# A change to a kernel

A Trainium2 kernel in raw Bass. Each change is traced through the code before it is run; then its result is given, and at the end why.

## The inputs

From the reference program:

~~~python
kernel_name = 'mk_adj_preln_d4_adj_r2_ff6ac5'
~~~

The reference program's inputs, by name, type and shape:

~~~text
x: float32 [8, 1024, 128]
adj: int32 [1024, 1024]
L0_gnn_Wq: float32 [128, 128]
L0_gnn_bq: float32 [128]
L0_gnn_Wk: float32 [128, 128]
L0_gnn_bk: float32 [128]
L0_gnn_Wv: float32 [128, 128]
L0_gnn_bv: float32 [128]
L0_gnn_Wo: float32 [128, 128]
L0_gnn_bo: float32 [128]
L0_gnn_gamma: float32 [128]
L0_gnn_beta: float32 [128]
L1_gnn_W: float32 [128, 128]
L1_gnn_a: float32 [256, 1]
L2_gnn_W: float32 [128, 128]
L2_gnn_a: float32 [256, 1]
L3_gnn_mlp1_w: float32 [128, 256]
L3_gnn_mlp1_b: float32 [256]
L3_gnn_mlp2_w: float32 [256, 128]
L3_gnn_mlp2_b: float32 [128]
L3_gnn_W_fc: float32 [256, 256]
L3_gnn_a_fc: float32 [512, 1]
L3_gnn_W_hand: float32 [128, 128]
L3_gnn_a_hand: float32 [256, 1]
~~~

## The kernel

This version passes the check below. Parts that the changes do not touch are left out, as marked.

~~~python
import math
from contextlib import ExitStack
import concourse.bass as bass
from concourse import mybir
F32 = mybir.dt.float32
F32R = mybir.dt.float32r
BF16 = mybir.dt.bfloat16
I32 = mybir.dt.int32
ALU = mybir.AluOpType
ACT = mybir.ActivationFunctionType
AX_X = mybir.AxisListType.X
P = 128
# ... lines 13 to 16 left out
def nth(b, per, k):
    return b * per + k
# ... lines 19 to 27 left out
    def wait_apart(self, eng, sem, value):
        eng.wait_ge(sem, value)
        eng.sem_inc(self.passed, 1)
# ... lines 31 to 37 left out
def pipelined(eng, batches, step, lead):
    looped = batches - lead
    assert looped % 2 == 0 and looped >= 2
    with eng.Fori(0, looped // 2) as pair:
        for s in (0, 1):
            step(pair * 2 + s, s, pair, lead)
    for b in range(looped, batches):
        step(b, b % 2, b // 2, batches - 1 - b)
def masks_phase(nc, adj, clip_high, edge_bias, ident, NT, N):
    with ExitStack() as ctx:
        ph = Phase(nc, ctx, "high" if clip_high is not None else "bias")
# ... lines 49 to 99 left out
class Norm:
    def __init__(self, ph, NT, F, buffers=2):
        self.ph, self.NT, self.F = ph, NT, F
# ... lines 103 to 117 left out
        self.y_made = ph.sem("ln_y_made")
    def vector(self, dve, b, s, turn):
        self.statistics(dve, b, s, turn)
        self.scale(dve, b, s)
    def statistics(self, dve, b, s, turn):
        NT = self.NT
        dve.wait_ge(self.x_here[s], nth(turn, 16, 16))
        for t in range(NT):
            dve.bn_stats(self.stats[:, t, :], self.x[:, s, t, :]).then_inc(self.stats_made, 1)
        self.ph.wait_apart(dve, self.stats_made, nth(b, NT, NT))
        for t in range(NT):
            dve.bn_aggr(self.mv[:, t, :], self.stats[:, t, :]).then_inc(self.mv_made, 1)
        dve.wait_ge(self.mv_made, nth(b, NT, NT))
        dve.tensor_scalar(self.var_eps[:], self.mv[:, :, 1], LN_EPS, None, ALU.add).then_inc(self.eps_added, 1)
    def scale(self, dve, b, s):
        NT = self.NT
        dve.wait_ge(self.rstd_made, nth(b, 1, 1))
        for t in range(NT):
            dve.tensor_scalar(self.y[:, t, :], self.x[:, s, t, :], self.mv[:, t, 0:1], self.rstd[:, t:t + 1],
                              ALU.subtract, ALU.mult).then_inc(self.y_made, 1)
# ... lines 138 to 144 left out
    def gpsimd(self, pool, b):
        pool.wait_ge(self.eps_added, nth(b, 1, 1))
        pool.tensor_tensor(self.rstd[:], self.var_eps[:], self.minus_half[:], ALU.pow).then_inc(self.rstd_made, 1)
def gat_phase(nc, tag, B, N, F, edge_bias, ident, W, a, x_in, x_out, kind, resid=None, hT_in=None):
    NT = N // P
    HB = NT // 2
# ... lines 151 to 153 left out
    with ExitStack() as ctx:
        ph = Phase(nc, ctx, tag)
# ... lines 156 to 160 left out
        ln = Norm(ph, NT, F, buffers=1)
# ... lines 162 to 182 left out
        v = ph.sb("v", [P, 2, HB, F])
        vneg = ph.sb("vneg", [P, 2, HB, F])
        vexp = ph.sb("vexp", [P, 2, HB, F])
        res = ph.sb("res", [P, 2, HB, F])
# ... lines 187 to 190 left out
        acc = ph.ps("acc", [P, 2, HB, F])
# ... lines 192 to 209 left out
        prT_made = ph.sem("prT_made")
        weighed = ph.sem("weighed")
        rden_made = ph.sem("rden_made")
        v_made = ph.sem("v_made")
# ... lines 214 to 221 left out
        JOBS = 5 if normed else 4
# ... lines 223 to 228 left out
        def _(sp):
# ... lines 230 to 232 left out
            def load(b, s):
                sp.dma_start(x[:, s, :, :], rows(x_in, b)).then_inc(x_here[s], 16)
                if not normed:
                    sp.dma_start(rs[:, s, :, :], rows(resid, b)).then_inc(rs_here[s], 16)
            def load_input(b):
                first = isinstance(b, int) and b == 0
                if normed:
                    if not first:
                        ph.wait_apart(sp, ln.y_made, nth(b, NT, 0))
                    sp.dma_start(ln.x[:, 0, :, :], rows(x_in, b)).then_inc(ln.x_here[0], 16)
                else:
                    if not first:
                        ph.wait_apart(sp, work_full, nth(b, JOBS, 0))
                    sp.dma_start(hT[:], hT_in[b]).then_inc(hT_here, 16)
            load_input(0)
            load(0, 0)
            load_input(1)
            load(1, 1)
            load_input(2)
            def step(b, s, pair, left):
                for k in range(2):
                    ph.wait_apart(sp, res_made, nth(b, 2, k + 1))
                    sp.dma_start(rows(x_out, b)[:, k * HB:(k + 1) * HB, :], res[:, k, :, :]).then_inc(stored[k], 16)
                    if k == 0 and left >= 3:
                        load_input(b + 3)
                if left >= 2:
                    load(b + 2, s)
            pipelined(sp, B, step, 4)
            for k in range(2):
                sp.wait_ge(stored[k], 16 * B + 16)
        @block.gpsimd
        def _(pool):
            pool.sem_inc(weighed, 2)
            pool.sem_inc(prT_made, 2)
            pool.sem_inc(v_made, NT)
# ... lines 268 to 272 left out
            if normed:
# ... lines 274 to 276 left out
                def step(b, s, pair, left):
                    if left >= 2:
                        ln.gpsimd(pool, b + 2)
                pipelined(pool, B, step, 2)
        @block.vector
        def _(dve):
# ... lines 283 to 320 left out
            def divide(b, s, k):
                if k == 0:
                    dve.wait_ge(pr_made, nth(b, NT, NT))
                    dve.reciprocal(rden[:], den[:, s, :]).then_inc(rden_made, 1)
                    dve.wait_ge(rden_made, nth(b, 1, 1) + 1)
                dve.wait_ge(weighed, nth(b, NT, (k + 1) * HB) + 2)
                dve.wait_ge(stored[k], nth(b, 16, 16))
                for q in range(HB):
                    t = k * HB + q
                    dve.tensor_scalar(v[:, k, q, :], acc[:, k, q, :], rden[:, t:t + 1], None,
                                      ALU.mult).then_inc(v_made, 1)
                dve.wait_ge(v_made, nth(b, NT, (k + 1) * HB) + NT)
                if kind != "plain":
                    dve.tensor_scalar(vneg[:, k, :, :], v[:, k, :, :], 0.0, None, ALU.min).then_inc(vneg_made, 1)
            def post(b, s, half, k):
                xs = x[:, s, k * HB:(k + 1) * HB, :]
                if k == 0:
                    dve.wait_ge(x_here[s], nth(half, 16, 16))
# ... lines 339 to 349 left out
                if k == 0:
                    dve.wait_ge(rs_here[s], nth(half, 16, 16))
                dve.scalar_tensor_tensor(out=vneg[:, k, :, :], in0=v[:, k, :, :], scalar=-1.0,
                                         in1=rs[:, s, k * HB:(k + 1) * HB, :], op0=ALU.add,
# ... lines 354 to 357 left out
            def norm(b):
                if not isinstance(b, int) or b > 0:
                    dve.wait_ge(work_full, nth(b, JOBS, 1 - JOBS))
                ln.scale(dve, b, 0)
            if normed:
                ln.statistics(dve, 0, 0, 0)
                norm(0)
                ln.statistics(dve, 1, 0, 1)
                norm(1)
# ... lines 367 to 373 left out
            def step(b, s, pair, left):
                if left >= 2 and normed:
                    ln.statistics(dve, b + 2, 0, b + 2)
                if left >= 1:
                    for t in range(1, 3):
                        t_tile(b + 1, t)
                if left >= 2 and normed:
                    norm(b + 2)
                if left >= 1:
                    for t in range(3, NT):
                        t_tile(b + 1, t)
                divide(b, s, 0)
                if left >= 2:
                    maxima(b + 2, 0, 3)
                post(b, s, pair, 0)
                if left >= 2:
# ... lines 390 to 392 left out
                divide(b, s, 1)
                post(b, s, pair, 1)
            pipelined(dve, B, step, 2)
        @block.scalar
        def _(act):
            whole = work[:].rearrange("p a n -> p (a n)")
            def take_hT(b):
                if normed:
                    act.wait_ge(work_full, nth(b, JOBS, 1))
                    act.activation(hT[:], whole, ACT.Relu).then_inc(hT_made, 1)
            def take_s2(b):
                act.wait_ge(work_full, nth(b, JOBS, JOBS - 3))
# ... lines 405 to 407 left out
                act.activation(s2row4[:], whole, ACT.Copy, scale=4.0).then_inc(s2_made, 1)
            def take_H(b, s):
                for i, (t0, n) in enumerate(H_JOBS):
                    act.wait_ge(work_full, nth(b, JOBS, JOBS - 2 + i))
                    act.activation(H[:, s, t0:t0 + n, :],
                                   work[:, i % 2, 0:n * FE].rearrange("p (t f) -> p t f", t=n),
                                   ACT.Copy).then_inc(H_made, 1)
            def exps(b, s, t):
# ... lines 416 to 422 left out
                act.activation(pr[:, t, :], t_buf[:, t % TB, :], ACT.Exp, bias=shift[:, t:t + 1], scale=SLOPE,
                               accum_out=den[:, s, t:t + 1]).then_inc(pr_made, 1)
            def evac(b, t):
                act.wait_ge(turn_done, nth(b, NT, t + 1))
                act.wait_ge(weighed, nth(b, NT, t + 1))
                act.activation(prT[:, t % 2, :, :].rearrange("p a n -> p (a n)"), turned[:, t % 2, :],
                               ACT.Copy).then_inc(prT_made, 1)
# ... lines 430 to 441 left out
            take_hT(0)
            take_s2(0)
            take_H(0, 0)
            for t in range(NT):
                exps(0, 0, t)
            take_hT(1)
            take_s2(1)
            take_H(1, 1)
            evac(0, 0)
            evac(0, 1)
            def step(b, s, pair, left):
                for what in ORDER.split():
# ... lines 454 to 456 left out
                    elif what[0] == "n" and left >= 1:
# ... lines 458 to 460 left out
                    elif what[0] == "x" and left >= 1:
                        exps(b + 1, 1 - s, n)
                    elif what == "h" and left >= 2:
                        take_hT(b + 2)
                    elif what == "s" and left >= 2:
                        take_s2(b + 2)
                    elif what == "H" and left >= 2:
                        take_H(b + 2, s)
            pipelined(act, B, step, 2)
        @block.tensor
        def _(pe):
# ... lines 472 to 476 left out
            def turn_y(b):
                if normed:
                    pe.wait_ge(ln.y_made, nth(b, NT, NT))
# ... lines 480 to 505 left out
            def turn(b, t):
                pe.wait_ge(pr_made, nth(b, NT, t + 1))
                pe.wait_ge(prT_made, nth(b, NT, t + 1))
# ... lines 509 to 511 left out
            def weigh(b, s, t):
                k, q = t // HB, t % HB
                pe.wait_ge(prT_made, nth(b, NT, t + 1) + 2)
                if q == 0:
                    pe.wait_ge(v_made, nth(b, NT, (k + 1) * HB))
                for j in range(NT):
                    last = pe.matmul(acc[:, k, q, :], prT[:, t % 2, j, :], H[:, s, j, 0:F], start=(j == 0),
                                     stop=(j == NT - 1))
                last.then_inc(weighed, 1)
# ... lines 521 to 524 left out
            def step(b, s, pair, left):
                turn(b, 0)
                for t in range(NT):
                    if t + 1 < NT:
                        turn(b, t + 1)
                    if left >= 2 and t == 3:
                        turn_y(b + 2)
                    if left >= 2 and t == 4:
                        s2_product(b + 2)
                    weigh(b, s, t)
                if left >= 2:
                    H_products(b + 2)
            pipelined(pe, B, step, 2)
def fc_phase(nc, tag, B, N, F, ident, mlp1_w, mlp1_b, W, a, mlp2_w, mlp2_b, x_in, hT_out, h_out):
    NT = N // P
    HB = NT // 2
    W2 = 2 * F
    with ExitStack() as ctx:
        ph = Phase(nc, ctx, tag)
        ln = Norm(ph, NT, F)
        w1 = ph.sb("w1", [P, W2])
        b1 = ph.sb("b1", [P, 2])
        w_in = ph.sb("w_in", [P, 2, W2])
        wT = ph.sb("wT", [P, 2, W2])
        a_in = ph.sb("a_in", [P, 2, 2])
        wx = ph.sb("wx", [P, 2, W2 + 1])
        wa1 = ph.sb("wa1", [P, 2, 1])
        wa1_wide = ph.sb("wa1_wide", [P, 2, P])
        w2 = ph.sb("w2", [P, 2, F])
        b2 = ph.sb("b2", [P, 1])
        minus1 = ph.sb("minus1", [P, 1])
        hT = ph.sb("hT", [P, N])
        o1T = ph.sb("o1T", [P, 2, 2, N])
        H = ph.sb("H", [P, 2, NT, W2 + 2])
        f2max = ph.sb("f2max", [P, 1])
        G = ph.sb("G", [P, 1])
        mG8 = ph.sb("mG8", [P, 1])
        mG2 = ph.sb("mG2", [P, 1])
        E = ph.sb("E", [P, NT])
        D = ph.sb("D", [P, NT])
        F_raw = ph.sb("F_raw", [P, N])
        F_row = ph.sb("F_row", [P, N])
        prT = ph.sb("prT", [P, 2, NT, N])
        rden = ph.sb("rden", [P, NT])
        v = ph.sb("v", [P, 2, HB, W2])
        vexp = ph.sb("vexp", [P, 2, HB, W2])
        g = ph.sb("g", [P, 2, HB, W2])
        g2T = ph.sb("g2T", [P, 2, N])
        o2T = ph.sb("o2T", [P, 2, 512])
        o2 = ph.sb("o2", [P, 2, HB, F])
        work = ph.ps("work", [P, 2, 512])
        acc = ph.ps("acc", [P, 2, 512])
        gT_ps = ph.ps("gT_ps", [P, 2, 512])
        m2_ps = ph.ps("m2_ps", [P, 512])
        nat_ps = ph.ps("nat_ps", [P, HB, F])
        w_here = ph.sem("w_here")
        w_turned = ph.sem("w_turned")
        wT_made = ph.sem("wT_made")
        wa_done = ph.sem("wa_done")
        wa_copied = ph.sem("wa_copied")
        wext_made = ph.sem("wext_made")
        ones_made = ph.sem("ones_made")
        work_full = ph.sem("work_full")
        hT_made = ph.sem("hT_made")
        o1_made = ph.sem("o1_made")
        H_made = ph.sem("H_made")
        f2max_made = ph.sem("f2max_made")
        G_made = ph.sem("G_made")
        mG_made = ph.sem("mG_made")
        ED_made = ph.sem("ED_made")
        F_made = ph.sem("F_made")
        F_cut = ph.sem("F_cut")
        prT_made = ph.sem("prT_made")
        acc_done = ph.sem("acc_done")
        rden_made = ph.sem("rden_made")
        v_made = ph.sem("v_made")
        vneg_made = ph.sem("vneg_made")
        exp1_made = ph.sem("exp1_made")
        exp2_made = ph.sem("exp2_made")
        g_made = ph.sem("g_made")
        gT_done = ph.sem("gT_done")
        g2T_made = ph.sem("g2T_made")
        m2_done = ph.sem("m2_done")
        o2T_made = ph.sem("o2T_made")
        nat_done = ph.sem("nat_done")
        o2_made = ph.sem("o2_made")
        o2T_stored = [ph.sem("o2T_stored0"), ph.sem("o2T_stored1")]
# ... lines 612 to 617 stand in the diff
        def _(sp):
            def load(b, s):
                sp.dma_start(ln.x[:, s, :, :], rows(x_in, b)).then_inc(ln.x_here[s], 16)
            load(0, 0)
            sp.dma_start(w_in[:], W.rearrange("(c p) n -> p c n", p=P)).then_inc(w_here, 16)
            for k in range(2):
                for c in range(2):
                    sp.dma_start(a_in[:, c, k:k + 1], a[k * W2 + c * P:k * W2 + (c + 1) * P, :]).then_inc(w_here, 16)
            sp.dma_start(w1[:], mlp1_w).then_inc(w_here, 16)
            for c in range(2):
                sp.dma_start(b1[:, c:c + 1], mlp1_b[c * P:(c + 1) * P].rearrange("(p o) -> p o", o=1)).then_inc(w_here, 16)
# ... lines 629 to 644 stand in the diff
        @block.gpsimd
        def _(pool):
            for s_, n in ((g2T_made, 2), (v_made, 2), (gT_done, 2), (m2_done, 2), (o2T_made, 1), (nat_done, 2),
                          (o2_made, 1), (o2T_stored[0], 16), (o2T_stored[1], 16), (o2_stored[0], 16),
                          (o2_stored[1], 16)):
                pool.sem_inc(s_, n)
            pool.memset(minus1[:], -1.0).then_inc(ones_made, 1)
            for s_ in range(2):
                pool.memset(H[:, s_, :, W2 + 1:W2 + 2], 1.0).then_inc(ones_made, 1)
            ln.gpsimd_consts(pool)
            def reduce_G(b):
                ph.wait_apart(pool, f2max_made, nth(b, 1, 1))
                pool.partition_all_reduce(G[:], f2max[:], P, bass.bass_isa.ReduceOp.max).then_inc(G_made, 1)
            ln.gpsimd(pool, 0)
# ... lines 659 to 668 stand in the diff
            dve.wait_ge(w_here, 16 * 10)
            dve.wait_ge(w_turned, 1)
            dve.tensor_copy(wT[:].rearrange("p c (e m) -> p c e m", e=2),
                            work[:, 0, :].rearrange("p (c e m) -> p c e m", c=2, e=2)).then_inc(wT_made, 1)
            dve.tensor_copy(wx[:, :, 1:W2 + 1], w_in[:]).then_inc(wext_made, 1)
            dve.wait_ge(wa_done, 1)
            for c in range(2):
                dve.tensor_copy(wa1[:, c, :], work[:, 1, 2 * c:2 * c + 1]).then_inc(wa_copied, 1)
                dve.tensor_copy(wx[:, c, 0:1], work[:, 1, 2 * c + 1:2 * c + 2]).then_inc(wext_made, 1)
# ... lines 678 to 687 stand in the diff
                    dve.wait_ge(G_made, nth(b, 1, 0))
                dve.tensor_reduce(f2max[:], H[:, s, :, 0], AX_X, ALU.max).then_inc(f2max_made, 1)
            def minus_G(b):
                dve.wait_ge(G_made, nth(b, 1, 1))
                if not isinstance(b, int) or b > 0:
                    dve.wait_ge(F_made, nth(b, 1, 0))
                dve.tensor_scalar(mG8[:], G[:], -(1.0 - SLOPE), None, ALU.mult).then_inc(mG_made, 1)
                dve.tensor_scalar(mG2[:], G[:], -SLOPE, None, ALU.mult).then_inc(mG_made, 1)
            def cut_F(b):
                dve.wait_ge(F_made, nth(b, 1, 1))
                if not isinstance(b, int) or b > 0:
                    dve.wait_ge(prT_made, nth(b, NT, 0))
                dve.tensor_scalar(F_row[:], F_raw[:], 1.0, None, ALU.min).then_inc(F_cut, 1)
                dve.wait_ge(F_cut, nth(b, 1, 1))
                dve.wait_ge(ED_made, nth(b, 2, 2))
            def probs(b, s, j0, j1):
                for j in range(j0, j1):
                    dve.tensor_scalar(prT[:, s, j, :], F_row[:], E[:, j:j + 1], D[:, j:j + 1], ALU.max,
                                      ALU.mult).then_inc(prT_made, 1)
            def divide(b, t):
                dve.wait_ge(acc_done, nth(b, NT, t + 1))
                dve.reciprocal(rden[:, t:t + 1], acc[:, t % 2, W2:W2 + 1]).then_inc(rden_made, 1)
                dve.wait_ge(rden_made, nth(b, NT, t + 1))
                dve.tensor_scalar(v[:, t // HB, t % HB, :], acc[:, t % 2, 0:W2], rden[:, t:t + 1], None,
                                  ALU.mult).then_inc(v_made, 1)
            def negative(b, k):
                dve.wait_ge(v_made, nth(b, NT, (k + 1) * HB) + 2)
                dve.tensor_scalar(vexp[:, k, :, :], v[:, k, :, :], 0.0, None, ALU.min).then_inc(vneg_made, 1)
            def positive(b, k):
                dve.wait_ge(exp2_made, nth(b, 2, k + 1))
                dve.wait_ge(gT_done, nth(b, 2, k + 1))
                dve.scalar_tensor_tensor(out=g[:, k, :, :], in0=v[:, k, :, :], scalar=0.0, in1=vexp[:, k, :, :],
                                         op0=ALU.max, op1=ALU.add).then_inc(g_made, 1)
            def add_o1(b, s, k):
                dve.wait_ge(gT_done, nth(b, 2, k + 1) + 2)
                dve.wait_ge(m2_done, nth(b, 2, k + 1))
# ... lines 724 to 760 stand in the diff
            two = lambda ap: ap.rearrange("p a n -> p (a n)")
            def take_hT(b):
                act.wait_ge(work_full, nth(b, JOBS, 1))
                act.activation(hT[:], two(work[:]), ACT.Relu).then_inc(hT_made, 1)
            def take_o1(b, s, c):
                act.wait_ge(work_full, nth(b, JOBS, 2 + c))
                if c == 0 and (not isinstance(b, int) or b > 0):
                    act.wait_ge(g2T_made, nth(b, 2, 0))
                act.activation(o1T[:, s, c, :], two(work[:]), ACT.Relu, bias=b1[:, c:c + 1]).then_inc(o1_made, 1)
            def take_H(b, s, i):
                act.wait_ge(work_full, nth(b, JOBS, 4 + i))
                act.activation(H[:, s, 2 * i:2 * i + 2, 0:W2 + 1], work[:, :, 0:W2 + 1], ACT.Copy).then_inc(H_made, 1)
            def exp_f2(b, s):
                act.wait_ge(mG_made, nth(b, 2, 2))
                if not isinstance(b, int) or b > 0:
                    act.wait_ge(prT_made, nth(b, NT, 0))
                act.activation(E[:], H[:, s, :, 0], ACT.Exp, bias=mG8[:], scale=1.0 - SLOPE).then_inc(ED_made, 1)
                act.activation(D[:], H[:, s, :, 0], ACT.Exp, bias=mG2[:], scale=SLOPE).then_inc(ED_made, 1)
            def exp_f1(b):
                act.wait_ge(work_full, nth(b, JOBS, 8))
                if not isinstance(b, int) or b > 0:
                    act.wait_ge(F_cut, nth(b, 1, 0))
                act.activation(F_raw[:], two(work[:]), ACT.Exp, bias=mG8[:], scale=-(1.0 - SLOPE)).then_inc(F_made, 1)
            def elu_exps(b, k):
                act.wait_ge(vneg_made, nth(b, 2, k + 1))
                act.activation(vexp[:, k, :, :], vexp[:, k, :, :], ACT.Exp).then_inc(exp1_made, 1)
                act.wait_ge(exp1_made, nth(b, 2, k + 1))
                act.activation(vexp[:, k, :, :], vexp[:, k, :, :], ACT.Exp, bias=minus1[:]).then_inc(exp2_made, 1)
            def take_o2T(b, k):
                act.wait_ge(m2_done, nth(b, 2, k + 1) + 2)
                act.wait_ge(o2T_stored[k], nth(b, 16, 16))
                act.wait_ge(nat_done, nth(b, 2, k + 1))
                act.activation(o2T[:, k, :], m2_ps[:], ACT.Relu, bias=b2[:]).then_inc(o2T_made, 1)
            def take_o2(b, k):
                act.wait_ge(nat_done, nth(b, 2, k + 1) + 2)
                act.wait_ge(o2_stored[k], nth(b, 16, 16))
                act.activation(o2[:, k, :, :], nat_ps[:], ACT.Copy).then_inc(o2_made, 1)
            act.wait_ge(w_here, 16 * 10)
            act.wait_ge(ones_made, 3)
            take_hT(0)
            take_o1(0, 0, 0)
            take_o1(0, 0, 1)
            for i in range(4):
# ... lines 804 to 829 stand in the diff
            pe.wait_ge(w_here, 16 * 10)
            for e in range(2):
                for c in range(2):
                    last = pe.transpose(work[:, 0, (2 * e + c) * P:(2 * e + c + 1) * P], w_in[:, c, e * P:(e + 1) * P],
                                        ident[:])
            last.then_inc(w_turned, 1)
            pe.wait_ge(wT_made, 1)
            for c in range(2):
                for e in range(2):
                    last = pe.matmul(work[:, 1, 2 * c:2 * c + 2], wT[:, e, c * P:(c + 1) * P], a_in[:, e, :],
                                     start=(e == 0), stop=(e == 1))
            last.then_inc(wa_done, 1)
            pe.wait_ge(wext_made, 5)
            pe.wait_ge(ones_made, 3)
            def job(b, s, n):
                if n == 0:
                    pe.wait_ge(ln.y_made, nth(b, NT, NT))
                    if not isinstance(b, int) or b > 0:
                        pe.wait_ge(F_made, nth(b, 1, 0))
                    for t in range(NT):
                        last = pe.transpose(work[:, t // 4, (t % 4) * P:(t % 4 + 1) * P], ln.y[:, t, :], ident[:])
                elif n in (1, 2):
                    pe.wait_ge(hT_made, nth(b, 1, 1))
                    if n == 2:
                        pe.wait_ge(o1_made, nth(b, 2, 1))
                    c = n - 1
                    for k in range(2):
                        last = pe.matmul(work[:, k, :], w1[:, c * P:(c + 1) * P], hT[:, k * 512:(k + 1) * 512],
                                         start=True, stop=True)
                elif n < 7:
                    i = n - 3
                    if i == 0:
                        pe.wait_ge(o1_made, nth(b, 2, 2))
                    else:
                        pe.wait_ge(H_made, nth(b, 4, i))
                    for q in range(2):
                        t = 2 * i + q
                        for c in range(2):
                            last = pe.matmul(work[:, q, 0:W2 + 1], o1T[:, s, c, t * P:(t + 1) * P], wx[:, c, :],
                                             start=(c == 0), stop=(c == 1))
                else:
                    pe.wait_ge(H_made, nth(b, 4, 4))
                    for k in range(2):
                        for c in range(2):
# ... lines 874 to 887 stand in the diff
                for q in range(HB):
                    for c in range(2):
                        last = pe.transpose(gT_ps[:, c, q * P:(q + 1) * P], g[:, k, q, c * P:(c + 1) * P], ident[:])
                last.then_inc(gT_done, 1)
            def mlp2(b, k):
                pe.wait_ge(g2T_made, nth(b, 2, k + 1) + 2)
                pe.wait_ge(o2T_made, nth(b, 2, k) + 1)
                for c in range(2):
                    last = pe.matmul(m2_ps[:], w2[:, c, :], g2T[:, c, k * 512:(k + 1) * 512], start=(c == 0),
                                     stop=(c == 1))
                last.then_inc(m2_done, 1)
            def turn_o2(b, k):
                pe.wait_ge(o2T_made, nth(b, 2, k + 1) + 1)
                pe.wait_ge(o2_made, nth(b, 2, k) + 1)
                for q in range(HB):
                    last = pe.transpose(nat_ps[:, q, :], o2T[:, k, q * P:(q + 1) * P], ident[:])
# ... lines 904 to 925 stand in the diff
            10: [("k", 0)], 11: [("k", 1)]}
    FINISH = {3: [("R", 3), ("R", 0)], **{u: [("R", u)] for u in (2, *range(4, 16))}}
    FINISH_TAIL = {1: [("R", 1)]}
    LATE_TAIL = {0: [("O", 0), ("O", 1)]}
    R_ORDER = [1, 2, 3, 0] + list(range(4, 16))
    def __init__(self, B):
        self.B = B
    def does(self, b):
        if not isinstance(b, int):
            return True, True, True
        return b + 1 < self.B, 1 <= b <= self.B, b >= 2
    def at(self, b, u):
        prep, finish, _ = self.does(b)
        return (self.PREP.get(u, []) if prep else []) + (self.FINISH.get(u, []) if finish else [])
    def tail(self, b, u):
        _, finish, late = self.does(b)
        return (self.LATE_TAIL.get(u, []) if late else []) + (self.FINISH_TAIL.get(u, []) if finish else [])
    def order(self, b):
        return [j for u in range(16) for j in self.at(b, u) + self.tail(b, u)]
    def half_before(self, b):
        if isinstance(b, int) and (b <= 2 or b >= self.B - 1):
            return sum(len(self.order(i)) for i in range(-1, b)) // 2
        full = len(self.order(2)) // 2
        return (b - 2) * full + self.half_before(2)
    def index(self, b, job):
        return self.order(b).index(job)
    def bank(self, b, job):
        return self.index(b, job) % 2
    def count(self, b, job):
        return self.half_before(b) * 2 + (self.index(b, job) + 1)
    def uses(self, b, job):
        return self.half_before(b) + (self.index(b, job) // 2 + 1)
def attention_phase(nc, tag, B, N, F, heads, clip_high, ident, Wq, bq, Wk, bk, Wv, bv, Wo, bo, gamma, beta, x_in,
                    h_scratch, x_out):
    NT = N // P
    D = F // heads
    HALF = 512
    UN = 2 * NT
    SCALE = 1.0 / math.sqrt(D)
    jobs = Jobs(B)
    with ExitStack() as ctx:
        ph = Phase(nc, ctx, tag)
        ln = Norm(ph, NT, F, buffers=1)
        wT = ph.sb("wT", [P, 4, F])
        bias_q = ph.sb("bias_q", [P, 1])
        bias_k = ph.sb("bias_k", [P, 1])
        rows_in = ph.sb("rows_in", [P, 4, F])
        hot = ph.sb("hot", [P, 3 * UN])
        pick = ph.sb("pick", [P, UN, P], F32R)
        hT = ph.sb("hT", [P, N])
        hi = ph.sb("hi", [P, N], F32R)
        lo = ph.sb("lo", [P, N], F32R)
        qs = ph.sb("qs", [P, 2, heads, N], F32R)
        ks = ph.sb("ks", [P, 2, heads, N], F32R)
        vn = ph.sb("vn", [P, 2, NT, F])
        wt = ph.sb("wt", [P, 2, heads, HALF])
        ctxu = ph.sb("ctxu", [P, UN + 1, HALF])
        rec_hi = ph.sb("rec_hi", [P, HALF], F32R)
        rec_lo = ph.sb("rec_lo", [P, HALF], F32R)
        part = ph.sb("part", [P, 2, HALF])
        rec = hT[:, 0:HALF]
        total = ph.sb("total", [P, 2, HALF])
        z = ph.sb("z", [P, NT, F])
        w_in = z[:, 0:4, :]
        z_stats = ph.sb("z_stats", [P, NT, 6])
        z_mv = ph.sb("z_mv", [P, NT, 2])
        z_eps = ph.sb("z_eps", [P, NT])
        z_rstd = ph.sb("z_rstd", [P, NT])
        z_nmr = ph.sb("z_nmr", [P, NT])
        xe = ph.sb("xe", [P, NT, F])
        scores = ph.ps("scores", [P, heads, HALF])
        ctx_ps = ph.ps("ctx_ps", [P, HALF])
        sums = ph.ps("sums", [P, HALF])
        work = ph.ps("work", [P, 2, HALF])
        w_here = ph.sem("w_here")
        w_turned = ph.sem("w_turned")
        wT_made = ph.sem("wT_made")
        consts_zeroed = ph.sem("consts_zeroed")
# ... lines 1004 to 1043 left out
        def run_slots(eng, slot):
            for b in range(2):
                slot(b, b % 2, *jobs.does(b))
            with eng.Fori(0, (B - 4) // 2) as pair:
                for s in range(2):
                    slot(pair * 2 + (2 + s), s, True, True, True)
            for b in range(B - 2, B + 2):
                slot(b, b % 2, *jobs.does(b))
        def ahead(b):
            return not isinstance(b, int) or b + 2 < B
# ... lines 1054 to 1056 left out
        def _(sp):
            def load(b):
                sp.dma_start(ln.x[:, 0, :, :], rows(x_in, b)).then_inc(ln.x_here[0], 16)
            def store_h(b):
                ph.wait_apart(sp, ln.y_made, nth(b, NT, NT))
# ... lines 1062 to 1071 left out
            load(0)
# ... lines 1073 to 1079 left out
            load(1)
            stack(-1, 0, "q")
            stack(-1, 0, "k")
            def slot(b, s, prep, finish, late):
                if prep:
                    store_h(b + 1)
                    if ahead(b):
                        load(b + 2)
# ... lines 1088 to 1100 left out
            sp.wait_ge(stored, 16 * B)
# ... lines 1102 to 1149 left out
        def _(dve):
# ... lines 1151 to 1172 left out
            def do_job(job, b, s):
                kind, k = job
                if kind == "turn":
                    return
                bank = jobs.bank(b, job)
# ... lines 1178 to 1186 left out
                dve.wait_ge(work_full, jobs.count(b, job))
# ... lines 1188 to 1217 left out
            ln.statistics(dve, 0, 0, 0)
# ... lines 1219 to 1222 left out
            ln.statistics(dve, 1, 0, 1)
# ... lines 1224 to 1226 left out
            def slot(b, s, prep, finish, late):
                for u in range(UN):
# ... lines 1229 to 1234 left out
                    if isinstance(b, int) and b >= B:
# ... lines 1236 to 1244 left out
                    if u == 13 and ahead(b):
                        ln.statistics(dve, b + 2, 0, b + 2)
# ... lines 1247 to 1252 left out
        def _(act):
            def exps(b, u, p):
# ... lines 1255 to 1257 left out
                act.activation(wt[:, u % 2, 2 * p:2 * p + 2, :], scores[:, 2 * p:2 * p + 2, :], ACT.Exp,
                               scale=SCALE).then_inc(exp_made, 1)
# ... lines 1260 to 1266 left out
            def normalise(b):
# ... lines 1268 to 1271 left out
                for t in range(NT):
                    act.activation(ln.y[:, t, :], ln.x[:, 0, t, :], ACT.Relu, bias=ln.nmr[:, t:t + 1],
                                   scale=ln.rstd[:, t:t + 1]).then_inc(ln.y_made, 1)
            def normalise_z(b):
                act.wait_ge(z_nmr_made, nth(b, 1, 1))
                for t in range(NT):
                    act.activation(z[:, t, :], z[:, t, :], ACT.Identity, bias=z_nmr[:, t:t + 1],
                                   scale=z_rstd[:, t:t + 1]).then_inc(z_normed, 1)
            def do_job(job, b):
                kind, k = job
# ... lines 1282 to 1284 left out
                bank = jobs.bank(b, job)
                act.wait_ge(work_full, jobs.count(b, job))
# ... lines 1287 to 1306 left out
            def slot(b, s, prep, finish, late):
                attend = not isinstance(b, int) or b < B
# ... lines 1309 to 1328 left out
        def _(pe):
# ... lines 1330 to 1361 left out
            def do_job(job, b):
                kind, k = job
                cols = slice(k * HALF, (k + 1) * HALF)
                i, bank = jobs.index(b, job), jobs.bank(b, job)
# ... lines 1366 to 1368 left out
                if kind == "turn":
                    if k == 0:
                        pe.wait_ge(ln.y_made, nth(b + 1, NT, NT))
# ... lines 1372 to 1399 left out
            def slot(b, s, prep, finish, late):
                attend = not isinstance(b, int) or b < B
# ... lines 1402 to 1413 left out
def program(nc, x, adj, L0, L1, L2, L3, out):
    B, N, F = x.shape
    NT = N // P
    x1 = nc.dram_tensor("x1", (B, N, F), F32).ap()
    x2 = nc.dram_tensor("x2", (B, N, F), F32).ap()
    x3 = nc.dram_tensor("x3", (B, N, F), F32).ap()
    h0 = nc.dram_tensor("h0", (B, N, F), F32).ap()
    o2 = nc.dram_tensor("o2", (B, N, F), F32).ap()
    o2T = nc.dram_tensor("o2T", (B, F, N), F32).ap()
    mlp1_w, mlp1_b, mlp2_w, mlp2_b, W_fc, a_fc, W_hand, a_hand = L3
    with ExitStack() as ctx:
        ident = ctx.enter_context(nc.sbuf_tensor("ident", [P, P], F32))
        with ExitStack() as first:
            clip_high = first.enter_context(nc.sbuf_tensor("clip_high", [P, NT, N], F32))
            masks_phase(nc, adj, clip_high, None, ident, NT, N)
            attention_phase(nc, "att", B, N, F, HEADS, clip_high, ident, *L0, x, h0, x1)
        edge_bias = ctx.enter_context(nc.sbuf_tensor("edge_bias", [P, NT, N], BF16))
        masks_phase(nc, adj, None, edge_bias, ident, NT, N)
        gat_phase(nc, "gat1", B, N, F, edge_bias, ident, *L1, x1, x2, "elu")
        gat_phase(nc, "gat2", B, N, F, edge_bias, ident, *L2, x2, x3, "plain")
        fc_phase(nc, "fc", B, N, F, ident, mlp1_w, mlp1_b, W_fc, a_fc, mlp2_w, mlp2_b, x3, o2T, o2)
        gat_phase(nc, "hand", B, N, F, edge_bias, ident, W_hand, a_hand, x3, out, "hand", o2, o2T)
# ... lines 1436 to 1456 left out
~~~

## The check

Each version is built for the chip and then run in the instruction-level simulator with its race detector on. The run must end, and the outputs must be finite and agree with the reference within bounds. A version can fail by a data race, a semaphore race, a deadlock, NaN or inf, wrong values, a read of memory that it has not written, or a refusal by the build. The simulator fills memory that was never written with NaN and refuses most reads of bytes that still belong to an earlier tile.

## Change 1, to the kernel above

~~~diff
--- before.py
+++ after.py
@@ -612,6 +612,7 @@
         o2_stored = [ph.sem("o2_stored0"), ph.sem("o2_stored1")]
         block = ctx.enter_context(nc.Block())
         JOBS = 8
+        TURN_AT = 7
         def rows(dram, b):
             return dram[b].rearrange("(t p) f -> p t f", p=P)
         @block.sync
@@ -629,16 +630,18 @@
             sp.dma_start(w2[:], mlp2_w.rearrange("(c p) n -> p c n", p=P)).then_inc(w_here, 16)
             sp.dma_start(b2[:], mlp2_b.rearrange("(p o) -> p o", o=1)).then_inc(w_here, 16)
             load(1, 1)
+            sp.wait_ge(ln.y_made, nth(0, NT, NT))
+            load(2, 0)
             def step(b, s, pair, left):
-                if left >= 2:
-                    ph.wait_apart(sp, ln.y_made, nth(b, NT, NT))
-                    load(b + 2, s)
+                if left >= 3:
+                    ph.wait_apart(sp, ln.y_made, nth(b + 1, NT, NT))
+                    load(b + 3, 1 - s)
                 for k in range(2):
                     ph.wait_apart(sp, o2T_made, nth(b, 2, k + 1) + 1)
                     sp.dma_start(hT_out[b][:, k * 512:(k + 1) * 512], o2T[:, k, :]).then_inc(o2T_stored[k], 16)
                     ph.wait_apart(sp, o2_made, nth(b, 2, k + 1) + 1)
                     sp.dma_start(rows(h_out, b)[:, k * HB:(k + 1) * HB, :], o2[:, k, :, :]).then_inc(o2_stored[k], 16)
-            pipelined(sp, B, step, 2)
+            pipelined(sp, B, step, 4)
             for k in range(2):
                 sp.wait_ge(o2T_stored[k], 16 * B + 16)
                 sp.wait_ge(o2_stored[k], 16 * B + 16)
@@ -659,10 +662,10 @@
             ln.gpsimd(pool, 1)
             reduce_G(0)
             def step(b, s, pair, left):
+                if left >= 2:
+                    ln.gpsimd(pool, b + 2)
                 if left >= 1:
                     reduce_G(b + 1)
-                if left >= 2:
-                    ln.gpsimd(pool, b + 2)
             pipelined(pool, B, step, 2)
         @block.vector
         def _(dve):
@@ -678,10 +681,10 @@
             dve.wait_ge(wa_copied, 2)
             for c in range(2):
                 dve.tensor_copy(wa1_wide[:, c, :], wa1[:, c, :].broadcast_to([P, P])).then_inc(wext_made, 1)
-            def norm(b, s, half):
+            def norm(b, s):
                 if not isinstance(b, int) or b > 0:
                     dve.wait_ge(work_full, nth(b, JOBS, 1 - JOBS))
-                ln.vector(dve, b, s, half)
+                ln.scale(dve, b, s)
             def top_f2(b, s):
                 dve.wait_ge(H_made, nth(b, 4, 4))
                 if not isinstance(b, int) or b > 0:
@@ -724,37 +727,45 @@
                 dve.scalar_tensor_tensor(out=g2T[:, :, k * 512:(k + 1) * 512], in0=gT_ps[:], scalar=-1.0,
                                          in1=o1T[:, s, :, k * 512:(k + 1) * 512], op0=ALU.add,
                                          op1=ALU.add).then_inc(g2T_made, 1)
-            norm(0, 0, 0)
-            norm(1, 1, 0)
+            for b in range(2):
+                ln.statistics(dve, b, b, 0)
+                norm(b, b)
             top_f2(0, 0)
             minus_G(0)
             cut_F(0)
             probs(0, 0, 0, NT)
+            divide(0, 0)
+            divide(0, 1)
             def step(b, s, pair, left):
-                more = left >= 1
-                for t in range(HB):
-                    divide(b, t)
+                more, n, o = left >= 1, b + 1, 1 - s
+                divide(b, 2)
+                if left >= 2:
+                    ln.statistics(dve, b + 2, s, pair + 1)
+                divide(b, 3)
                 negative(b, 0)
+                if left >= 2:
+                    norm(b + 2, s)
                 divide(b, 4)
                 positive(b, 0)
+                if more:
+                    top_f2(n, o)
                 divide(b, 5)
-                if more:
-                    top_f2(b + 1, 1 - s)
-                divide(b, 6)
                 add_o1(b, s, 0)
                 if more:
-                    minus_G(b + 1)
+                    minus_G(n)
+                    cut_F(n)
+                    probs(n, o, 0, HB)
+                divide(b, 6)
+                if more:
+                    probs(n, o, HB, NT)
                 divide(b, 7)
                 negative(b, 1)
                 if more:
-                    cut_F(b + 1)
-                    probs(b + 1, 1 - s, 0, HB)
+                    divide(n, 0)
                 positive(b, 1)
+                add_o1(b, s, 1)
                 if more:
-                    probs(b + 1, 1 - s, HB, NT)
-                add_o1(b, s, 1)
-                if left >= 2:
-                    norm(b + 2, s, pair + 1)
+                    divide(n, 1)
             pipelined(dve, B, step, 2)
         @block.scalar
         def _(act):
@@ -804,26 +815,29 @@
                 take_H(0, 0, i)
             exp_f2(0, 0)
             exp_f1(0)
+            take_hT(1)
+            take_o1(1, 1, 0)
             def step(b, s, pair, left):
                 more, n, o = left >= 1, b + 1, 1 - s
                 if more:
-                    take_hT(n)
-                    take_o1(n, o, 0)
                     take_o1(n, o, 1)
                     take_H(n, o, 0)
                     take_H(n, o, 1)
+                    take_H(n, o, 2)
                 elu_exps(b, 0)
                 if more:
-                    take_H(n, o, 2)
                     take_H(n, o, 3)
                     exp_f2(n, o)
+                    exp_f1(n)
                 take_o2T(b, 0)
-                if more:
-                    exp_f1(n)
                 take_o2(b, 0)
                 elu_exps(b, 1)
                 take_o2T(b, 1)
+                if left >= 2:
+                    take_hT(b + 2)
                 take_o2(b, 1)
+                if left >= 2:
+                    take_o1(b + 2, s, 0)
             pipelined(act, B, step, 2)
         @block.tensor
         def _(pe):
@@ -874,14 +888,16 @@
                             last = pe.matmul(work[:, k, :], wa1_wide[:, c, :], o1T[:, s, c, k * 512:(k + 1) * 512],
                                              start=(c == 0), stop=(c == 1))
                 last.then_inc(work_full, 1)
-            def weigh(b, s, t):
-                if t == 0:
-                    pe.wait_ge(prT_made, nth(b, NT, NT))
-                pe.wait_ge(v_made, nth(b, NT, t + 1))
-                for j in range(NT):
+            def weigh(b, s, t, half):
+                if half == 0:
+                    pe.wait_ge(v_made, nth(b, NT, t + 1))
+                for j in range(half * HB, (half + 1) * HB):
+                    if t == 0:
+                        pe.wait_ge(prT_made, nth(b, NT, j + 1))
                     last = pe.matmul(acc[:, t % 2, 0:W2 + 1], prT[:, s, j, t * P:(t + 1) * P],
                                      H[:, s, j, 1:W2 + 2], start=(j == 0), stop=(j == NT - 1))
-                last.then_inc(acc_done, 1)
+                if half == 1:
+                    last.then_inc(acc_done, 1)
             def turn_g(b, k):
                 pe.wait_ge(g_made, nth(b, 2, k + 1))
                 pe.wait_ge(g2T_made, nth(b, 2, k) + 2)
@@ -904,22 +920,36 @@
                 last.then_inc(nat_done, 1)
             for n in range(JOBS):
                 job(0, 0, n)
+            for t in range(2):
+                for half in range(2):
+                    weigh(0, 0, t, half)
+            job(1, 1, 0)
+            job(1, 1, 1)
             def step(b, s, pair, left):
                 more = left >= 1
-                if more:
-                    job(b + 1, 1 - s, 0)
-                for t in range(NT):
-                    weigh(b, s, t)
-                    if more and t + 1 < JOBS:
-                        job(b + 1, 1 - s, t + 1)
-                    if t == 5:
+                for i in range(2 * (NT - 2)):
+                    weigh(b, s, 2 + i // 2, i % 2)
+                    if more and i + 2 < JOBS:
+                        job(b + 1, 1 - s, i + 2)
+                    if i == TURN_AT:
                         turn_g(b, 0)
-                    if t == 6:
+                    if i == TURN_AT + 3:
                         mlp2(b, 0)
                 turn_o2(b, 0)
+                if more:
+                    weigh(b + 1, 1 - s, 0, 0)
+                    weigh(b + 1, 1 - s, 0, 1)
                 turn_g(b, 1)
+                if more:
+                    weigh(b + 1, 1 - s, 1, 0)
                 mlp2(b, 1)
+                if more:
+                    weigh(b + 1, 1 - s, 1, 1)
+                if left >= 2:
+                    job(b + 2, s, 0)
                 turn_o2(b, 1)
+                if left >= 2:
+                    job(b + 2, s, 1)
             pipelined(pe, B, step, 2)
 class Jobs:
     PREP = {3: [("turn", 0)], 4: [("turn", 1)], 5: [("q", 0)], 6: [("q", 1)], 7: [("v", 0)], 8: [("v", 1)],
~~~

### Trace

Step 1, the hunks. Take NT = 8, HB = 4, JOBS = 8.
- `TURN_AT = 7`: a Python constant.
- SP: a third load before the loop, `load(b + 3, 1 - s)` in it, lead 4; touches `ln.x`, `x_here`, `y_made`.
- Pool: `ln.gpsimd(b + 2)` now precedes `reduce_G(b + 1)`.
- `norm`: `ln.scale` only; `statistics` is called apart.
- Vector: new order of divides, probs, statistics and norm; two divides of the next batch move ahead.
- Scalar: `take_hT` and `take_o1(.,.,0)` move one step earlier; `exp_f1` moves before `take_o2T`.
- Tensor: `weigh` in halves; weigh t = 0, 1 and jobs 0, 1 move one step earlier.

Step 2, loads. `load(2, 0)` overwrites `ln.x[:, 0]` after `sp.wait_ge(ln.y_made, nth(0, NT, NT))` = 8, which is all of scale(0). The statistics of batch 0 read the buffer earlier, and their `stats_made` wait stands before scale. Step 0 waits 16 and loads batch 3 into slot 1, free after scale(1). A middle step b waits 8(b+1)+8 and fills slot 1-s, which is the parity of b+3. In the tail, b = B-4 has left = 3 and loads B-1; b = B-3 loads nothing. Every batch is loaded once. The reader is `ln.statistics(dve, b + 2, s, pair + 1)`: batch 2 waits 32 on `x_here[0]`, reached by exactly two loads. Two loads are never in flight on one `x_here`, because y_made cannot reach its value before the first was waited for. The lead of 4 needs B-4 even and at least 2; the gat phase calls `pipelined(sp, B, step, 4)` with the same B, so the assertion holds.

Step 3, the Norm buffers. Is `y` overwritten while the transpose reads it? norm(b+2) waits work_full 8(b+2)-7 = 8(b+1)+1, job 0 of b+1, issued in PE step b-1. For norm(1) the value is 1, job(0,0,0). `var_eps` is rewritten after scale(b+1) waited `rstd_made`, so Pool has read it. `rstd` is rewritten after eps_added of b+2, which follows scale(b+1) on the strict-FIFO Vector queue, and a wait on `stats_made` and `mv_made` lies between. Pool's new order, rstd(b+2) then G(b+1), matches Vector's: statistics(b+2) before `top_f2(n, o)`. With the old Pool order norm(b+2) would have waited on a later `top_f2`; the swap removes that cycle.

Step 4, prologue across engines. PE runs jobs 0 to 7 of batch 0, then weigh(0,t=0), which waits prT_made 1 to 8 and v_made 1; the Pool increment gives 2. t = 1 waits v_made 2. Vector does probs(0) and then divide(0,0), divide(0,1) on acc_done 1, 2. job(1,1,0) waits y_made 16 and F_made 1; both are produced before. Scalar's `take_hT(1)` waits work_full 9 and gives hT_made 2 for job(1,1,1). `take_o1(1, 1, 0)` waits work_full 10 and g2T_made 2, the initial value. Nothing here waits on step 0.

Step 5, a middle step b, n = b+1, in search of a cycle.
- i = 0: weigh t = 2 waits v_made 8b+3, less 2 is divide(b,0), done. Job 2 waits o1_made 2n+1, from Scalar's preceding step.
- i = 1, 2, 3, 4: jobs 3 to 6 need take_o1(n,1), take_H 0, 1, 2, which all stand before `elu_exps(b, 0)`. weigh t = 4 needs divide(b,2), acc_done from i = 1.
- i = 5: job 7 needs `take_H(n, o, 3)`, behind `elu_exps(b, 0)`, behind negative(b,0), behind divide(b,3), acc_done from i = 3. Statistics(b+2) lies before it, on a load issued in SP step b-1. No return to i = 5.
- i = 7: turn_g(b,0) needs positive(b,0), which precedes `divide(b, 5)` on Vector. Before it norm(b+2) needs only Pool; divide(b,4) needs i = 5. Done.
- i = 10: mlp2(b,0) needs add_o1(b,0), behind divide(b,5) (acc_done from i = 7) and turn_g(b,0).

Step 6, the end of the step. Vector then waits G(n) and `exp_f1(n)`; Scalar reaches it after `exp_f2(n, o)`, which needs minus_G(n), issued just before. `take_o2T(b, 0)` follows and releases turn_o2(b,0). weigh(n,0) waits v_made 8n+1, less 2 is divide(b,6), and all eight probs; both stand before divide(b,7). turn_g(b,1) needs positive(b,1), behind divide(n,0), whose acc_done comes from weigh(n,0,1), issued earlier on PE. positive(b,1) also needs elu_exps(b,1), behind take_o2(b,0), behind turn_o2(b,0). weigh(n,1) waits divide(b,7). mlp2(b,1) needs add_o1(b,1), which stands before `divide(n, 1)`. job(b+2,0) needs norm(b+2) and F_made b+2, both past. take_o2T(b,1) then releases turn_o2(b,1); take_hT(b+2) finds job(b+2,0) issued before that turn, and job(b+2,1) waits that hT. No cycle.

Step 7, does the earlier work overwrite data?
- `acc`: banks t%2. weigh(n,0) follows divide(b,6), weigh(n,1) follows divide(b,7). Between halves only other banks are written (`work`, `m2_ps`), so the start flag's clearing, which the Trainium skill's PSUM page confines to the bank and quadrants written, does not reach the open sum. `start=(j == 0)` occurs only in half 0, `stop` and the increment only in half 1.
- `prT[o]`: probs(n) follows divide(b-1,7), so all weigh(b-1) are complete.
- `H[o]`: take_H(n) follows job 3 of n, issued after weigh(b-1,7) in PE order; the skill's TensorE page says matmuls complete in program order.
- `o1T[s]`: take_o1(b+2,s,0) waits g2T_made 2b+4, less 2 is add_o1(b,1).
- `hT`: take_hT(b+2) waits job 0 of b+2, behind jobs 1 and 2 of n.
- `work`: job 0 of b+2 waits F_made b+2, the last read of n; job 1 waits hT_made, job 2 o1_made.
- `v[:, 0, 0:2]`: divide(n,0) and (n,1) come after positive(b,0), and add_o1(b,0) between them waits gT_done of turn_g(b,0), which waited g_made of positive(b,0); positive(b,1) reads half 1.
- `F_raw`: exp_f1(n) waits F_cut n. `E`, `D`: exp_f2(n) waits prT_made 8n.

Step 8, reads before writes and operand legality. weigh no longer waits for all probs at once, but t = 0 waits `nth(b, NT, j + 1)` per j, and later t follow it in order. H is covered through probs, ED_made, G and `top_f2`, which waits H_made 4n+4. No new operand form or buffer appears; PSUM stays at eight banks.

Step 9, tails. b = B-2 (left 1): PE does jobs 2 to 7 and weigh 0, 1 of B-1; Scalar and Vector match; no job of B. b = B-1: i runs 12 weighs, then both turns, with no `more`. Final SP waits of 16B+16 match B stores plus the Pool 16. Counts agree on all engines.

Step 10, weighing. No fault met. The riskiest new access is weigh(n, 0) writing `acc` bank 0 inside step b; `pe.wait_ge(v_made, nth(b, NT, t + 1))` closes it against divide(b,6). Some Norm lines and the Phase class are left out, a small remainder of doubt. The forecast is that the version passes.

Verdict before the run: it passes the check (chance of passing: 90 in 100).

### Result

The version passed the check.

## Why change 1 passed

A near version deadlocked:

~~~text
DeadlockException: Deadlock detected!
simulate(): machine quiescent with 8 timeline(s) still parked — deadlock:
  Core 0: PE waits for DVE, DVE waits for PE.
  The program has branches, so an instruction said to be still to come may never run.
  Core 0: PE is stuck at I-11591 (EventSemaphore, just before kernel.py:912): fc_g2T_made (Sem136) is 3 and must be >= 4. DVE I-10717 (TensorScalarPtr, kernel.py:727) adds 1 on each pass of its loop, and DVE is stuck in that loop at I-10771; 7 more instructions would add to it.
[cut]
~~~

From that version to this one:

~~~diff
--- before.py
+++ after.py
@@ -764,7 +764,7 @@
                     divide(n, 0)
                 positive(b, 1)
+                add_o1(b, s, 1)
                 if more:
                     divide(n, 1)
-                add_o1(b, s, 1)
             pipelined(dve, B, step, 2)
         @block.scalar
~~~

The easiest place to break is the end of a step, where weigh of the next batch is interleaved with the tail of the current one. On PE, `mlp2(b, 1)` stands before `weigh(b + 1, 1 - s, 1, 1)`, and only half 1 increments `acc_done`. So Vector's `divide(n, 1)`, waiting on `acc_done` 8n + 2, cannot finish until PE passes `mlp2(b, 1)`. That call waits `g2T_made` 2b + 4, which the second `add_o1` of the step supplies.

In the passing version `add_o1(b, s, 1)` precedes `divide(n, 1)`. Its `gT_done` wait is met by `turn_g(b, 1)`, issued before `mlp2(b, 1)`; its `m2_done` wait 2b + 2 needs only earlier batches and the initial 2. Nothing points back.

The near version puts `divide(n, 1)` first. The message shows PE held at `fc_g2T_made` 3, needing 4: at b = 0 that is the initial 2 plus `add_o1(0, s, 0)`, and the missing increment is `add_o1(0, s, 1)`. DVE is inside the loop with that instruction still to come. Its wait is not printed; likely it is `acc_done` 10, from weigh t = 1 of batch 1.

The deciding rule comes from the code and the message: no engine may wait for a result that another queue issues only behind a wait on the first engine's later instruction.

On a chip. No chip run of this version is shown, and a pass in the simulator leaves that open.

The trace in hindsight. The forecast was right. Step 6 decided it: "mlp2(b,1) needs add_o1(b,1), which stands before `divide(n, 1)`" is exactly the order that the near version reverses. Recounted, `nth(0, 2, 2) + 2` is 4, `acc_done` for `divide(1, 1)` is 10, and weigh t = 1 needs `v_made` 8n + 2, which `divide(b, 7)` completes. Step 10's doubt over the left-out Norm and Phase lines is settled for the simulator only; its choice of the `acc` write as the riskiest access was a judgement, and the near run shows the ordering of step 6 to be at least as fragile.

To carry over. When work of the next batch is pulled into the current step, lay the two engines' orders side by side: a consumer moved forward on one queue must not precede the instruction that releases a wait standing before its producer on the other.
